# A change to a kernel

A Trainium2 kernel in raw Bass. Each change is traced through the code before it is run; then its result is given, and at the end why.

## The inputs

From the reference program:

~~~python
kernel_name = 'mk_macaron_d1_jaxref_r8_037da5'
~~~

The reference program's inputs, by name, type and shape:

~~~text
L0_attn_hidden_states: float32 [16, 256, 128]
L0_attn_W_qkv: float32 [128, 512]
L0_attn_W_g: float32 [128, 256]
L0_attn_W_proj: float32 [256, 128]
L0_attn_decay: float32 [8]
L0_ffn_Wq: float32 [128, 128]
L0_ffn_bq: float32 [128]
L0_ffn_Wk: float32 [128, 128]
L0_ffn_bk: float32 [128]
L0_ffn_Wv: float32 [128, 128]
L0_ffn_bv: float32 [128]
L0_ffn_Wo: float32 [128, 128]
L0_ffn_bo: float32 [128]
L0_ffn_router_w: float32 [128, 1]
L0_ffn_router_b: float32 [1]
L0_ffn_W1: float32 [4, 128, 512]
L0_ffn_b1: float32 [4, 512]
L0_ffn_W2: float32 [4, 512, 128]
L0_ffn_b2: float32 [4, 128]
L0_ffn_ln1_g: float32 [128]
L0_ffn_ln1_b: float32 [128]
L0_ffn_ln2_g: float32 [128]
L0_ffn_ln2_b: float32 [128]
~~~

## The kernel

This version passes the check below. Parts that the changes do not touch are left out, as marked.

~~~python
import numpy as np
import concourse.bass as bass
from concourse import mybir
from contextlib import ExitStack
FP32 = mybir.dt.float32
FP32R = mybir.dt.float32r
INT32 = mybir.dt.int32
BF16 = mybir.dt.bfloat16
ALU = mybir.AluOpType
ACT = mybir.ActivationFunctionType
AX = mybir.AxisListType
P = 128
BATCH, SEQ, DM = 16, 256, 128
TT = SEQ // P
LN_EPS = 1e-5
NH, HD = 16, 8
GROUPS, GH = 4, 4
NE, DFF = 4, 512
CHUNKS = NE * DFF // P
CPE = DFF // P
SCALE = HD ** -0.5
RH, RK, RV, RGROUPS = 8, 16, 32, 4
QK_DIM, V_DIM, SCALE_BASE, GN_EPS = 128, 256, 512.0, 1e-5
MAGIC = 0x5F3759DF
TILE = 256
TILES = BATCH + NE - 1
SEEN = 11
# ... lines 28 to 34 stand in the diff
RING = 8
ROW = 2 * DM + 1
XT_RING = 9
VC = 32
# ... lines 39 to 60 left out
def rotary_tables():
    f = np.float32
    half = QK_DIM // 2
# ... lines 64 to 66 left out
    inv_freq = f(1.0) / f(10000.0) ** (np.arange(half, dtype=f) / f(half))
    angle = pos[:, None] * inv_freq[None, :]
    sin, cos = np.sin(angle), np.cos(angle)
    sign = np.tile(np.array([-1.0, 1.0], f), half)[:, None]
# ... lines 71 to 74 left out
def constants():
# ... lines 76 to 84 left out
    tile_rows = np.tile(np.arange(TILES, dtype=np.float32) * TILE, (P, 1))
# ... lines 86 to 92 left out
def packed(A):
    A = dict(A)
    columns = A.pop("W_qkv").T
    A["W_qkv"] = np.concatenate([spread_heads(columns[0:QK_DIM]), spread_heads(columns[QK_DIM:2 * QK_DIM]), columns[2 * QK_DIM:]], 0).T
    A["Wo"] = pair_heads(A["Wo"])
    A["w_att"] = np.concatenate([A.pop(n) for n in ("Wq", "Wk", "Wv", "Wo")], 1)
    A["bias_rows"] = np.concatenate([A.pop("b1").reshape(CHUNKS, P), A.pop("bq")[None], A.pop("bk")[None], pair_heads(A["bv"])[None]], 0)
    A["vecs"] = np.concatenate([A.pop(n).reshape(-1) for n in ("bv", "bo", "ln1_g", "ln1_b", "ln2_g", "ln2_b", "router_w", "router_b")])
    return A
def wait(eng, sem, value):
    if isinstance(value, int) and value <= 0:
        return
    eng.wait_ge(sem, value)
def build(nc, A):
    ctx = ExitStack()
    with ctx:
        def sb(name, shape, dt=FP32):
            return ctx.enter_context(nc.sbuf_tensor(name, shape, dt))
        def sem(name):
            return ctx.enter_context(nc.semaphore(name))
        xs = sb("xs", [P, BATCH, TT, DM])
        rows = sb("rows", [P, BATCH, TT, ROW])
        x1_all, resid, row_token = rows[:, :, :, 0:DM], rows[:, :, :, DM:2 * DM], rows[:, :, :, 2 * DM:ROW]
        stage = rows[:].rearrange("p b t c -> p (b t c)")[:, 0:2048]
        n_att = P + 1 + GH * HD + GH
        n_tri = n_att + TT * NE
        n_row = n_tri + P + TT * NE
        n_tok = n_row + TILES + NE
        small = sb("small", [P, n_tok + BATCH * TT + NE + 2])
        tokens = small[:, n_tok:n_tok + BATCH * TT].rearrange("p (b t a) -> p b t a", t=TT, a=1)
        tri = small[:, n_tri:n_tri + P]
        start_counts = small[:, n_tri + P:n_row]
        tile_rows, round_up = small[0:1, n_row:n_row + TILES], small[0:1, n_row + TILES:n_row + TILES + NE]
        round_down = small[0:1, n_tok + BATCH * TT:n_tok + BATCH * TT + NE]
        parity = small[:, n_tok + BATCH * TT + NE:]
        ident, ones_col = small[:, 0:P], small[:, P:P + 1]
        sel_att = small[:, P + 1:n_att]
        eidx = small[:, n_att:n_tri].rearrange("p (t e) -> p t e", t=TT)
        ident_r = sb("ident_r", [P, P], FP32R)
# ... lines 132 to 142 stand in the diff
        bv_b, bo_b, g1_b, b1_b, g2_b, b2_b, rw_b = (vecs[:, n * P:(n + 1) * P] for n in range(7))
        rb_b = vecs[:, 7 * P:7 * P + 1]
        eps_col = sb("eps_col", [P, 1])
        half_root = sb("half_root", [P, 16])
# ... lines 147 to 149 left out
        s_nat = sb("s_nat", [P, TT, DM])
# ... lines 151 to 167 left out
        token_bufs = sb("token_bufs", [P, 9, TT, DM])
        y1, n1, xt1, rprod = (token_bufs[:, n] for n in range(4))
        bv_rep = token_bufs[:, 8, 0, :]
        probs_flat = probs[:].rearrange("p r t q -> p (r t q)")
        xs_flat = xs[:].rearrange("p b t d -> p (b t d)")
        hid = xs_flat[:, 0:2048].rearrange("p (n c q) -> p n c q", n=2, c=CPE)
# ... lines 174 to 179 stand in the diff
        pos_f = sb("pos_f", [P, TT, NE])
        pos_all = sb("pos_all", [P, BATCH, TT], INT32)
        tick = sb("tick", [1, 128])
        tl_i = sb("tl_i", [1, 2, NE], INT32)
        tl_f = sb("tl_f", [1, 2, NE])
        tl_g = sb("tl_g", [1, 3, TILES])
        tl_r = sb("tl_r", [1, 2, TILES])
        tile_at = sb("tile_at", [1, 2, TILES], INT32)
        te_i = sb("te_i", [1, 2, NE], INT32)
        te_f = sb("te_f", [1, 2, NE])
        te_g = sb("te_g", [1, 3, EARLY])
        te_r = sb("te_r", [1, 2, EARLY])
# ... lines 192 to 194 left out
        later_rows = sb("later_rows", [1, TILES])
# ... lines 196 to 214 left out
        wproj = sb("wproj", [P, 2, DM])
# ... lines 216 to 243 left out
        x_mid = nc.dram_tensor("x_mid", (BATCH * SEQ, DM), FP32, kind="Internal").ap()
        w_pack = nc.dram_tensor("w_pack", (NE, P, PACK), FP32, kind="Internal").ap()
        decay_rows = nc.dram_tensor("decay_rows", (RH, P, 513), FP32, kind="Internal").ap()
        duo = [ctx.enter_context(nc.psum_tensor(f"duo{n}", [P, 1024], FP32)) for n in range(4)]
        bank = [duo[n // 2][:, (n % 2) * 512:(n % 2) * 512 + 512] for n in range(8)]
        score_duo, prob_duo = duo[0], duo[1]
        score_bank, prob_bank = bank[0:2], bank[2:4]
        pv_bank, bank_a, bank_b, bank_c = bank[4], bank[5], bank[6], bank[7]
        ld_x, ld_xs, ld_xr, ld_b, ld_a, ld_c = sem("ld_x"), sem("ld_xs"), sem("ld_xr"), sem("ld_b"), sem("ld_a"), sem("ld_c")
        ld_w, ld_e, ld_r, ld_d, sel_ready = sem("ld_w"), sem("ld_e"), sem("ld_r"), sem("ld_d"), sem("sel_ready")
        set_dve, set_pe, set_act, set_pool, set_prow, set_scr = sem("set_dve"), sem("set_pe"), sem("set_act"), sem("set_pool"), sem("set_prow"), sem("set_scr")
        prep_ln, ln1, ln2 = sem("prep_ln"), sem("ln1"), sem("ln2")
        seed = {"ln2": sem("seed_ln2")}
        neg_mean = {"prep": sem("neg_mean_prep"), "ln1": sem("neg_mean_ln1")}
        ln_sem = {"prep": prep_ln, "ln1": ln1, "ln2": ln2}
        sT_ps, sT_ready = sem("sT_ps"), sem("sT_ready")
        qk_ps, hi_ready, lo_ready = sem("qk_ps"), sem("hi_ready"), sem("lo_ready")
        v_ps, v_ready, va_ready, vb_ready = sem("v_ps"), sem("v_ready"), sem("va_ready"), sem("vb_ready")
        resid_ready, last_scaled = sem("resid_ready"), sem("last_scaled")
        ex_ps, ex_ready = sem("ex_ps"), sem("ex_ready")
        score_ps, max_done, m_ps, q2_ready = sem("score_ps"), sem("max_done"), sem("m_ps"), sem("q2_ready")
        prob_ps, exp_done, pv_done = sem("prob_ps"), sem("exp_done"), sem("pv_done")
        un_ready, att_ps, att_ready = sem("un_ready"), sem("att_ps"), sem("att_ready")
        attT_ps, attT_ready, wo_ps, y1_ready = sem("attT_ps"), sem("attT_ready"), sem("wo_ps"), sem("y1_ready")
        x1_ready, router, pos_ps, pos_ready, sorted_out = sem("x1_ready"), sem("router"), sem("pos_ps"), sem("pos_ready"), sem("sorted_out")
# ... lines 269 to 277 stand in the diff
        rqk_ps, rot_ready, rqk_ready, heads_ready = sem("rqk_ps"), sem("rot_ready"), sem("rqk_ready"), sem("heads_ready")
        rv_ps, rv_ready, z_ps, th_ready, gz_ready = sem("rv_ps"), sem("rv_ready"), sem("z_ps"), sem("th_ready"), sem("gz_ready")
        rs_ps, ret_ready, ro_ps = sem("rs_ps"), sem("ret_ready"), sem("ro_ps")
        oT_ready, on_ps, sq_ready, on_ready = sem("oT_ready"), sem("on_ps"), sem("sq_ready"), sem("on_ready")
        yr_ready, yT_ps, yT_ready, pr_ps, xr_done = sem("yr_ready"), sem("yT_ps"), sem("yT_ready"), sem("pr_ps"), sem("xr_done")
        block = ctx.enter_context(nc.Block())
# ... lines 284 to 301 left out
        def slots(first, last):
            return range(first, last + 1)
        def at(b, base):
            return bass.ds(b - base, 1)
# ... lines 306 to 309 left out
        def is_last(b, base):
            return isinstance(b, int) and b == base + BATCH - 1
        def drained(i, base):
# ... lines 313 to 318 stand in the diff
            return pv_bank if k < EARLY else bank[4 + k % 2]
        def heads_bank(b):
            return bank[5] if final(b) else bank[6]
        def tokens_bank(b):
            return bank[4] if final(b) else bank[6]
        def output_bank(b):
            return (bank[7] if b == BATCH - 3 else bank[2]) if late(b) else bank[4]
        @block.sync
        def _(sp):
            xv = A["x"].rearrange("b (t p) d -> p b t d", p=P)
            sp.dma_start(xs[:, 0:2], xv[:, 0:2]).then_inc(ld_x, 16)
            sp.dma_start(bias_rows, A["bias_rows"]).then_inc(ld_b, 16)
            sp.dma_start(small[:], A["c_small"]).then_inc(ld_b, 16)
            sp.dma_start(w_att[:].rearrange("p n d -> p (n d)"), A["w_att"]).then_inc(ld_a, 16)
# ... lines 333 to 338 stand in the diff
            sp.dma_start(sinT[:].rearrange("p a t -> p (a t)"), A["c_sin"]).then_inc(ld_r, 16)
            sp.dma_start(wqkv[:], A["W_qkv"]).then_inc(ld_r, 16)
            sp.dma_start(wg[:], A["W_g"]).then_inc(ld_r, 16)
            sp.dma_start(wproj[:], A["W_proj"].rearrange("(a p) d -> p a d", p=P)).then_inc(ld_r, 16)
            sp.dma_start(dec[:, 0:1], A["decay"].rearrange("(h a) -> h a", a=1)).then_inc(ld_r, 16)
            sp.wait_ge(set_zero, 2)
            def clear_rows(n):
# ... lines 346 to 365 stand in the diff
            def experts(ph):
                first = ph * TILES
                def row_of(k):
# ... lines 369 to 371 left out
                def load_x(k):
                    n = first + k
# ... lines 374 to 377 left out
                    if k == EARLY:
                        sp.wait_ge(sorted_out, (ph + 1) * 16 * (BATCH - SEEN) * TT)
                    sp.dma_start(xt[k % XT_RING], x_sorted[ph][bass.ds(row, TILE), :].rearrange("(t p) c -> p t c", p=P)).then_inc(xt_in[n % XT_RING], 16)
                def load_w(k):
                    n = first + k
                    wait(sp, up_ps, 4 * (n - 2))
# ... lines 384 to 391 stand in the diff
                    load_w(k)
                for k in range(3, EARLY):
                    load_x(k)
                    load_w(k)
                sp.wait_ge(tiles_ready, (ph + 1) * TILE_STEPS)
                load_x(EARLY)
                load_w(EARLY)
                load_x(EARLY + 1)
                for k in range(EARLY + 1, TILES):
                    if k + 1 < TILES:
                        load_x(k + 1)
                    load_w(k)
                for n in range(3):
                    sp.wait_ge(yo_out[n], 32 * ((first + TILES - 1 - n) // 3 + 1))
            experts(0)
            xm = x_mid.rearrange("(b t p) d -> p b t d", t=TT, p=P)
# ... lines 408 to 414 stand in the diff
            pe.wait_ge(ld_b, N_LDB)
            pe.transpose(bank_a[:, 0:CHUNKS + 3], bias_rows, ident[0:CHUNKS + 3, 0:CHUNKS + 3]).then_inc(set_pe, 1)
            turn = {}
# ... lines 418 to 421 left out
            idle_turns(2, bank[3])
# ... lines 423 to 443 left out
            def expand(b, g):
# ... lines 445 to 447 left out
                for n in range(2):
                    half = o[:, n * SEQ:(n + 1) * SEQ]
                    pe.matmul(half, sel_r[:, g, 2 * n, :], qk_hi[:, n, :], start=True, stop=False)
                    last = pe.matmul(half, sel_r[:, g, 2 * n + 1, :], qk_lo[:, n, :], start=False, stop=True)
# ... lines 452 to 460 left out
            def score_burst(b, h, b2, h2, first, second, turned=None):
                if first:
# ... lines 463 to 465 left out
                if second:
                    if h2 % GH == 0:
                        pe.wait_ge(q2_ready, b2 * 4 + h2 // GH + 1)
                    if turned == 1:
                        pe.wait_ge(max_done, (b2 + 1) * (NH // 2))
                    wait(pe, exp_done, b2 * (NH // 2) + h2 // 2 - (1 if turned else 0))
                banks = score_bank if turned is not None and turned % 2 else prob_bank
                for t in range(TT):
                    for n in range(2):
                        if first:
# ... lines 476 to 478 left out
                    for n in range(2):
                        if second:
                            last = shifted_part(b2, h2 + n, t, banks)
# ... lines 482 to 490 left out
            def weigh_values(b, g):
# ... lines 492 to 498 left out
                half, second = g // 2, g % 2
                into = pv_bank[:, half * SEQ:(half + 1) * SEQ]
                for t in range(TT):
                    for j in range(GH):
                        first = P * second + VC * j
                        last = pe.matmul(into[32 * j:32 * j + 32, :], v_st[:, half, t, first:first + VC], probs[:, (g * GH + j) % RING, t, :],
                                         start=(t == 0 and not second), stop=(t == TT - 1 and second == 1), skip_group_check=True)
                last.then_inc(pv_done, 1)
            def att_to_tokens(b):
                pe.wait_ge(un_ready, b * 2 + 2)
                o = take("b", att_ready, b + 1)
                for t in range(TT):
                    for half in range(2):
                        last = pe.transpose(o[:, (2 * t + half) * P:(2 * t + half + 1) * P], att_un[:, half, t * P:(t + 1) * P], ident[:])
# ... lines 513 to 543 left out
            def tiles(ph):
                first, base = ph * TILES, ph * BATCH
                def x_to_dims(k):
                    n = first + k
                    pe.wait_ge(xt_in[n % XT_RING], 16 * (n // XT_RING + 1))
                    if k == 0:
# ... lines 550 to 556 stand in the diff
                def up(k):
                    n = first + k
# ... lines 559 to 568 stand in the diff
                        pe.wait_ge(early_ready, ph * EARLY_STEPS + 13)
                        pe.wait_ge(un_ready, 2 * (base + BATCH))
                    if k == EARLY:
                        pe.wait_ge(tiles_ready, (ph + 1) * TILE_STEPS)
                    e = pe.value_load(tile_at[0:1, 1, k:k + 1], min_val=0, max_val=NE - 1)
                    pe.wait_ge(h_ready, 4 * n + 4)
                    wait(pe, z_ready, n if k <= EARLY else n - 1)
                    for t in range(TT):
                        for c in range(CPE):
                            last = pe.matmul(sum_bank(k)[:, t * P:(t + 1) * P], hid[:, n % 2, c, t * P:(t + 1) * P],
                                             w2[:, bass.ds(e * CPE + c, 1), :], start=(c == 0), stop=(c == CPE - 1))
                    last.then_inc(down_ps, 1)
                return x_to_dims, up, down
            def experts(ph, attend):
                base = ph * BATCH
                x_to_dims, up, down = tiles(ph)
                attend(base + 16, slots(0, 4))
                if ph == 0:
                    pe.wait_ge(ld_e, N_LDE)
# ... lines 588 to 609 left out
                for k in range(5, TILES + 1):
                    if k + 1 < TILES:
                        x_to_dims(k + 1)
                    if k < TILES:
                        up(k)
                    down(k - 1)
            def phase(base):
# ... lines 617 to 619 left out
                def body(i, part=range(PAIRS)):
# ... lines 621 to 626 left out
                    for p in part:
# ... lines 628 to 636 left out
                        if isinstance(i, int) and i == base and p in FIRST_IDLE[base // BATCH]:
                            idle_turns(FIRST_IDLE[base // BATCH][p], bank[3] if p < 5 else pv_bank)
# ... lines 639 to 684 left out
            def retention():
# ... lines 686 to 688 left out
                def queries_keys(b):
                    pe.wait_ge(rT_ready, b + 1)
                    for n in range(2):
                        pe.matmul(bank[7][:, n * SEQ:(n + 1) * SEQ], wqkv[:, n * P:(n + 1) * P], sT[:], start=True, stop=True)
                    wait(pe, rv_ready, b)
                    for n in range(2):
                        last = pe.matmul(bank[5][:, n * SEQ:(n + 1) * SEQ], wqk_sw[:, n * P:(n + 1) * P], sT[:], start=True, stop=True)
                    last.then_inc(rqk_ps, 1)
                def out_to_tokens(b):
# ... lines 698 to 700 left out
                    for t in range(TT):
                        for half in range(2):
                            last = pe.transpose(tokens_bank(b)[:, (2 * t + half) * P:(2 * t + half + 1) * P],
                                                outT[:, half, t * P:(t + 1) * P], ident[:])
                    last.then_inc(on_ps, 1)
                def scores(b, n):
                    pe.wait_ge(heads_ready, b * 3 + 2 + n)
                    wait(pe, ret_ready, b * 4 + 2 * n)
                    for j in range(4):
                        rows_j = slice(32 * j, 32 * j + 32)
                        pe.matmul(bank[j][:, 0:256], k_heads[rows_j, n, 0:P], q_heads[rows_j, :], start=True, stop=True)
                    for j in range(4):
                        rows_j = slice(32 * j, 32 * j + 32)
                        last = pe.matmul(bank[j][:, 256:384], k_heads[rows_j, n, P:2 * P], q_heads[rows_j, P:2 * P], start=True, stop=True)
                    last.then_inc(rs_ps, 1)
                def gates(b):
                    wait(pe, xr_done, b - 3)
                    for t in range(TT):
                        last = pe.matmul(bank[4][:, t * SEQ:(t + 1) * SEQ], sT[:, t * P:(t + 1) * P], wg[:], start=True, stop=True)
# ... lines 720 to 732 left out
                def gated_to_dims(b):
# ... lines 734 to 742 left out
                    for half in range(2):
                        for t in range(TT):
                            last = pe.transpose(output_bank(b)[:, (2 * half + t) * P:(2 * half + t + 1) * P],
                                                y_ret[:, t, half * P:(half + 1) * P], ident[:])
                    last.then_inc(yT_ps, 1)
                def values(b):
                    pe.wait_ge(rot_ready, b * 2 + 2)
                    for t in range(TT):
                        last = pe.matmul(bank[5][:, t * SEQ:(t + 1) * SEQ], sT[:, t * P:(t + 1) * P], wv_cen[:], start=True, stop=True)
                    last.then_inc(rv_ps, 1)
                def to_dims(b):
                    pe.wait_ge(rln, b * 8 + 8)
                    wait(pe, rot_ready, b * 2 - 1)
                    for t in range(TT):
                        last = pe.transpose(bank[7][:, t * P:(t + 1) * P], s_nat[:, t, :], ident[:])
                    last.then_inc(rT_ps, 1)
                def project(b):
                    pe.wait_ge(yT_ready, b + 1)
                    for t in range(TT):
                        for half in range(2):
                            last = pe.matmul(output_bank(b)[:, t * P:(t + 1) * P], yT[:, half, t * P:(t + 1) * P], wproj[:, half, :],
                                             start=(half == 0), stop=(half == 1))
# ... lines 765 to 794 left out
            idle_turns(1, bank[3])
# ... lines 796 to 799 left out
            idle_turns(6, bank[3])
# ... lines 801 to 803 left out
            idle_turns(4, bank[3])
# ... lines 805 to 813 left out
            pe.wait_ge(yo_ready, TILES)
            idle_turns(32, bank[3])
# ... lines 816 to 836 left out
        @block.scalar
        def _(act):
            act.preload_act_table_set("natural_log_exp_and_others")
            act.wait_ge(set_pe, 1)
            act.activation(bias_cols[:], bank_a[:, 0:CHUNKS + 3], ACT.Copy).then_inc(set_act, 1)
# ... lines 842 to 848 left out
            def out_sT(b):
                act.wait_ge(sT_ps, b + 1)
                wait(act, v_ps, b)
                act.activation(sT[:], bank_b[:, 0:SEQ], ACT.Copy).then_inc(sT_ready, 1)
# ... lines 853 to 858 left out
            def out_v(b):
                act.wait_ge(v_ps, b + 1)
                wait(act, vb_ready, b)
                act.activation(v_nat[:].rearrange("p a t d -> p t a d"), bank_b[:, 0:SEQ].rearrange("p (t a d) -> p t a d", t=TT, a=2), ACT.Copy).then_inc(v_ready, 1)
# ... lines 863 to 867 left out
            def shift_q(b, g):
                act.wait_ge(m_ps, b * 4 + g + 1)
                wait(act, prob_ps, (b - 1) * (NH // 2) + 2 * g + 2)
                act.activation(q2_st[:, g, :], (bank_a, bank_a, bank_c, bank_a)[g][:, 0:SEQ], ACT.Copy).then_inc(q2_ready, 1)
# ... lines 872 to 878 left out
            def out_pv(b, half):
                act.wait_ge(pv_done, b * GROUPS + 2 * half + 2)
                if half == 0:
                    wait(act, att_ps, b)
                act.activation(att_un[:, half, :], pv_bank[:, half * SEQ:(half + 1) * SEQ], ACT.Copy).then_inc(un_ready, 1)
            def out_attT(b, base):
                act.wait_ge(attT_ps, b + 1)
                wait(act, wo_ps, b)
                act.activation(attT[:], (bank_b if is_last(b, base) else bank_c)[:, 0:SEQ], ACT.Copy).then_inc(attT_ready, 1)
            def tiles(ph):
                first = ph * TILES
                def copy_x(k):
# ... lines 891 to 897 stand in the diff
                    for c in range(CPE):
                        act.wait_ge(up_ps, 4 * n + c + 1)
                        act.activation(hid[:, n % 2, c, :], bank[c][:, 0:SEQ], ACT.Relu,
                                       bias=wside[:, n % 3, c:c + 1]).then_inc(h_ready, 1)
                def normal(k):
                    n = first + k
                    act.wait_ge(ln2, n * 8 + 8)
                    wait(act, yo_ready, n - 1)
                    for t in range(TT):
                        last = act.activation(zn[:, n % 2, t, :], z[:, n % 3, t, :], ACT.Identity, bias=drop[:, n % 2, t:t + 1], scale=unit[:, n % 2, t:t + 1])
                    last.then_inc(zn_ready, 1)
                return copy_x, relu, normal
            def experts(ph, attend):
                base, first = ph * BATCH, ph * TILES
                copy_x, relu, normal = tiles(ph)
# ... lines 913 to 920 left out
                seeds(first, "ln2")
# ... lines 922 to 924 left out
                seeds(first + 1, "ln2")
# ... lines 926 to 928 left out
                for k in range(4, TILES + 2):
                    if k + 1 < TILES:
                        copy_x(k + 1)
                    seeds(first + k - 2, "ln2")
                    if k < TILES:
# ... lines 934 to 969 left out
            def retention():
                act.wait_ge(x_back[0], 16)
                def out_tokens(b):
# ... lines 973 to 976 left out
                    act.activation(nrm, tokens_bank(b)[:].rearrange("p (t v) -> p t v", t=TT), ACT.Copy).then_inc(on_ready, 1)
                def gate_tanh(b):
                    act.wait_ge(z_ps, b + 1)
                    wait(act, gz_ready, b)
                    act.activation(tanh_z, bank[4][:].rearrange("p (t v) -> p t v", t=TT), ACT.Tanh, scale=0.5).then_inc(th_ready, 1)
                def out_gated(b):
                    act.wait_ge(yT_ps, b + 1)
                    wait(act, pr_ps, b)
                    act.activation(yT, output_bank(b)[:].rearrange("p (a t) -> p a t", a=2), ACT.Copy).then_inc(yT_ready, 1)
                def part_heads(b):
                    act.wait_ge(rqk_ready, b + 1)
                    wait(act, rs_ps, b * 2)
                    act.activation(q_heads[:], qk[:, 0, :], ACT.Copy).then_inc(heads_ready, 1)
                    for n in range(2):
                        act.activation(k_heads[:, n, :], qk[:, 1, :], ACT.Copy, scale=parity[:, n:n + 1]).then_inc(heads_ready, 1)
                def out_heads(b):
                    act.wait_ge(ro_ps, b * 2 + 2)
                    wait(act, on_ps, b)
                    act.activation(outT, heads_bank(b)[:].rearrange("p (a t) -> p a t", a=2), ACT.Copy).then_inc(oT_ready, 1)
                def out_values(b):
                    act.wait_ge(rv_ps, b + 1)
                    wait(act, ro_ps, b * 2)
                    act.activation(v_ret, bank[5][:].rearrange("p (t v) -> p t v", t=TT), ACT.Copy).then_inc(rv_ready, 1)
                def out_dims(b):
# ... lines 1001 to 1003 left out
                    act.activation(sT[:], bank[7][:, 0:SEQ], ACT.Copy).then_inc(rT_ready, 1)
# ... lines 1005 to 1046 left out
        @block.vector
        def _(dve):
# ... lines 1049 to 1052 left out
            dve.memset(took_to[:, NE:NE + 1], float(EARLY * TILE)).then_inc(set_dve, 1)
# ... lines 1054 to 1085 left out
            def layer_norm(b, which, src, dst, tiles=range(TT)):
                s, done = ln_scratch[which], ln_sem[which]
                for t in tiles:
# ... lines 1089 to 1106 left out
            def split_qk(b):
                for n in range(2):
# ... lines 1109 to 1111 left out
                    dve.scalar_tensor_tensor(qk_lo[:, n, :], bank_b[:, n * SEQ:(n + 1) * SEQ], bias_cols[:, CHUNKS + n:CHUNKS + n + 1],
                                             qk_hi[:, n, :].bitcast(FP32), ALU.add, ALU.subtract).then_inc(lo_ready, 1)
            def maximum(b, h):
# ... lines 1115 to 1118 left out
                rows = mx[:, g % 2, :, :].rearrange("p t (j c) -> p j t c", c=32)[:, j:j + 2, :, 3 * HD]
                with nc.allow_low_precision(reason="any shift near the maximum cancels in the softmax"):
                    dve.tensor_reduce(rows, score_duo[:].rearrange("p (n t k) -> p n t k", n=2, t=TT),
# ... lines 1122 to 1138 left out
            def last_scale(b):
                s = ln_scratch["ln1"]
                dve.wait_ge(ln1, b * 8 + 4)
                for t in range(TT):
                    dve.scalar_tensor_tensor(n1[:, t, :], y1[:, t, :], s["mv"][:, t, 0:1], g1_b, ALU.subtract, ALU.mult).then_inc(last_scaled, 1)
# ... lines 1144 to 1149 left out
            def route(b, base, n):
# ... lines 1151 to 1165 left out
                elif n == 5:
                    step = dve.tensor_tensor(rint[:, 2, :], rint[:, 0, :], rint[:, 1, :], ALU.subtract)
# ... lines 1168 to 1187 left out
            def early_table(ph, n):
# ... lines 1189 to 1204 left out
                elif n in (6, 7, 8):
                    e = n - 6
                    step = dve.tensor_scalar(te_g[:, e, :], tile_rows[:, 0:EARLY], last[:, e:e + 1], jump[:, e:e + 1], ALU.is_ge, ALU.mult)
                elif n == 9:
                    step = dve.tensor_tensor(te_r[:, 0, :], tile_rows[:, 0:EARLY], te_g[:, 0, :], ALU.add)
                elif n == 10:
                    step = dve.tensor_tensor(te_r[:, 1, :], te_r[:, 0, :], te_g[:, 1, :], ALU.add)
                elif n == 11:
                    step = dve.tensor_tensor(tile_at[:, 0, 0:EARLY], te_r[:, 1, :], te_g[:, 2, :], ALU.add)
                elif n == 12:
                    step = dve.tensor_scalar(tile_at[:, 1, 0:EARLY], tile_at[:, 0, 0:EARLY], 12, None, ALU.logical_shift_right)
                elif n == 13:
                    step = dve.tensor_scalar(took_to[:, 1:NE], last[:, 0:NE - 1], float(EARLY * TILE), None, ALU.min)
                elif n == 14:
                    step = dve.tensor_tensor(took[:], took_to[:, 1:NE + 1], took_to[:, 0:NE], ALU.subtract)
                elif n == 15:
                    step = dve.scalar_tensor_tensor(skip[:, 0:NE - 1], took[:, 1:NE], float(REGION), took[:, 0:NE - 1], ALU.add, ALU.subtract)
                else:
                    step = dve.tensor_scalar(later_rows[:, 0:TILES - EARLY], tile_rows[:, 0:TILES - EARLY], took_to[:, 1:2], None, ALU.add)
                step.then_inc(early_ready, 1)
            def tile_table(ph, part):
                up_to, n_tiles = tl_i[:, 0, :], tl_i[:, 1, :]
                jump, last = tl_f[:, 0, :], tl_f[:, 1, :]
                slot, left = tile_rows[:, 0:TILES - EARLY], slice(EARLY, TILES)
                for n in part:
# ... lines 1230 to 1237 left out
                    elif n == 2:
                        step = dve.scalar_tensor_tensor(last, n_tiles, float(TILE), took[:], ALU.mult, ALU.subtract)
# ... lines 1240 to 1246 left out
                    elif n == 9:
                        step = dve.tensor_tensor(tl_r[:, 0, left], later_rows[:, 0:TILES - EARLY], tl_g[:, 0, left], ALU.add)
# ... lines 1249 to 1253 left out
                        step = dve.tensor_scalar(tile_at[:, 1, left], tile_at[:, 0, left], 12, None, ALU.logical_shift_right)
                    elif n == 13:
                        step = dve.tensor_scalar(tile_at[:, 1, left], tile_at[:, 1, left], NE - 1, None, ALU.min)
# ... lines 1257 to 1262 stand in the diff
                    dve.wait_ge(xb_ready, n + 1)
                    dve.tensor_tensor(z[:, n % 3], sum_bank(k)[:, 0:SEQ].rearrange("p (t d) -> p t d", t=TT), xb[:, n % 3], ALU.add).then_inc(z_ready, 1)
                    dve.wait_ge(z_ready, n + 1)
                    layer_norm(n, "ln2", lambda t: z[:, n % 3, t, :], None)
                    dve.wait_ge(ln2, n * 8 + 2)
                    layer_norm_moments(n, "ln2")
                def moments(k):
                    n = first + k
                    for part in range(4):
                        layer_norm_end(n, "ln2", part)
                def finish(k):
                    n = first + k
                    dve.wait_ge(zn_ready, n + 1)
                    dve.tensor_tensor(zn[:, n % 2], zn[:, n % 2], g2_b.unsqueeze(1).to_broadcast([P, TT, P]), ALU.mult).then_inc(zg_ready, 1)
# ... lines 1277 to 1286 stand in the diff
                add_ffn(0)
                attend(base + 17, slots(3, 4))
                moments(0)
                attend(base + 17, slots(5, 5))
                add_ffn(1)
# ... lines 1292 to 1294 left out
                moments(1)
                add_ffn(2)
                attend(base + 18, slots(1, 3))
                attend(base + 18, slots(4, 7))
                finish(0)
                moments(2)
                add_ffn(3)
# ... lines 1302 to 1307 stand in the diff
                    if k == 5:
                        finish(2)
                    finish(k - 2)
# ... lines 1311 to 1371 left out
            def retention():
# ... lines 1373 to 1379 left out
                def normalized(b, t):
# ... lines 1381 to 1383 left out
                    dve.tensor_scalar(s_nat[:, t, :], xs[:, at(b, 0), t, :], mv_r[:, t, 0:1],
                                      rs["rln"]["v"][:, t:t + 1], ALU.subtract, ALU.mult).then_inc(rln, 1)
                def rotate(b, n):
# ... lines 1387 to 1389 left out
                    dve.tensor_tensor((rot_a, rot_b)[n], bank[7 - 2 * n][:].rearrange("p (a t) -> p a t", a=2),
                                      (cosT, sinT)[n][:], ALU.mult).then_inc(rot_ready, 1)
                def gate(b):
                    dve.wait_ge(th_ready, b + 1)
                    dve.scalar_tensor_tensor(rows[:, at(b, 0), :, 0:SEQ], tanh_z, 1.0, bank[4][:].rearrange("p (t v) -> p t v", t=TT),
# ... lines 1395 to 1455 left out
            dve.tensor_copy(sel_r[:].rearrange("p g k m -> p (g k m)"), stage[:, 0:2048]).then_inc(sel_ready, 1)
# ... lines 1457 to 1485 left out
        @block.gpsimd
        def _(pool):
# ... lines 1488 to 1493 left out
            def v_place(half, cols):
                blocks = v_st[:, half, :, :].rearrange("p t (a x) -> p (t a) x", a=2)
                return blocks[:, :, 0:GH * VC].rearrange("p n (j c) -> p n j c", c=VC)[:, :, :, cols]
            def fills():
                pool.memset(v_st[:], 0.0).then_inc(set_pool, 1)
                pool.wait_ge(set_pool, 2)
                for half in range(2):
                    last = pool.memset(v_place(half, slice(HD, HD + 1)), 1.0)
# ... lines 1502 to 1504 left out
                pool.memset(blank.rearrange("p (n c) -> p n c", c=ROW)[:, :, 2 * DM:ROW], 1.0).then_inc(set_zero, 1)
# ... lines 1506 to 1532 left out
            def place_v(b, half):
                if half == 0:
                    pool.wait_ge(v_ready, b + 1)
                wait(pool, pv_done, (b - 1) * GROUPS + 2 + 2 * half)
                src = v_nat[:, half, :, :].rearrange("p t (a j d) -> p (t a) j d", a=2, j=GH)
                pool.tensor_tensor(v_place(half, slice(0, HD)), src, ones_wide[:, 0:GH, :].unsqueeze(1).to_broadcast([P, 2 * TT, GH, HD]), ALU.mult).then_inc((va_ready, vb_ready)[half], 1)
# ... lines 1539 to 1555 left out
            def sort_out(b, base, bursts=None):
# ... lines 1557 to 1563 left out
                for t in range(TT):
                    if bursts is not None:
                        pool.wait_ge(prob_ps, bursts + t)
# ... lines 1567 to 1572 stand in the diff
                        place_v(i, 0)
                    if live(i, base) and live(i - 4, base):
                        sort_out(i - 4, base, (i - 1) * (NH // 2) + 6)
                    if live(i + 2, base):
# ... lines 1577 to 1586 left out
                    elif live(i - 2, base):
                        rstd(i - 2, "ln1")
                        wait(pool, x1_ready, (i - 2) * 2)
                        normalise(i - 2, "ln1", lambda t: y1[:, t, :], lambda t: n1[:, t, :], i - 1 - base // BATCH)
                        make_x1(i - 2, base)
                        route_product(i - 2, base)
# ... lines 1593 to 1599 stand in the diff
                    if live(i - 3, base) and not live(i + 1, base):
                        sort_out(i - 3, base)
                return body
            def tiles(ph):
                first = ph * TILES
                def add_b2(k, finished=None):
                    n = first + k
                    if finished is not None:
                        pool.wait_ge(yo_ready, first + finished + 1)
                    pool.wait_ge(xt_in[n % XT_RING], 16 * (n // XT_RING + 1))
                    pool.wait_ge(wt_in[n % 3], 32 * (n // 3 + 1))
                    wait(pool, z_ready, n - 2)
                    pool.tensor_tensor(xb[:, n % 3], xt[k % XT_RING][:, :, 0:DM], wide(wside[:, n % 3, CPE:]), ALU.add).then_inc(xb_ready, 1)
                def deliver(k, awaited=False):
                    n = first + k
                    if not awaited:
                        pool.wait_ge(yo_ready, n + 1)
                        beat()
                    home = x_mid if ph == 0 else A["out"].rearrange("b s d -> (b s) d")
                    for t in range(TT):
                        pool.indirect_dma_start(home, bass.IndirectOffsetOnAxis(xt[k % XT_RING][:, t, 2 * DM:ROW].bitcast(INT32), 0),
                                                yo[:, n % 3, t, :], None, bounds_check=BATCH * SEQ - 1, oob_is_err=False).then_inc(yo_out[n % 3], 16)
                return add_b2, deliver
            def experts(ph, attend):
                base = ph * BATCH
                add_b2, deliver = tiles(ph)
# ... lines 1626 to 1635 left out
                for k in range(5, TILES):
                    add_b2(k, k - 3)
                    deliver(k - 3, True)
                for k in range(TILES - 3, TILES):
                    deliver(k)
            def retention():
# ... lines 1642 to 1648 left out
                def gated(b):
# ... lines 1650 to 1652 left out
                    pool.tensor_tensor(y_ret, nrm, rows[:, at(b, 0), :, 0:SEQ], ALU.mult).then_inc(yr_ready, 1)
# ... lines 1654 to 1685 left out
INPUTS = {
# ... lines 1687 to 1689 left out
    "L0_ffn_router_b": "router_b", "L0_ffn_W1": "W1", "L0_ffn_b1": "b1", "L0_ffn_W2": "W2", "L0_ffn_b2": "b2",
    "L0_ffn_ln1_g": "ln1_g", "L0_ffn_ln1_b": "ln1_b", "L0_ffn_ln2_g": "ln2_g", "L0_ffn_ln2_b": "ln2_b",
}
def kernel(**inputs):
# ... lines 1694 to 1701 left out
    aps["out"] = nc.dram_tensor("out", (BATCH, SEQ, DM), FP32, kind="ExternalOutput").ap()
# ... lines 1703 to 1705 left out
~~~

## The check

Each version is built for the chip and then run in the instruction-level simulator with its race detector on. The run must end, and the outputs must be finite and agree with the reference within bounds. A version can fail by a data race, a semaphore race, a deadlock, NaN or inf, wrong values, a read of memory that it has not written, or a refusal by the build. The simulator fills memory that was never written with NaN and refuses most reads of bytes that still belong to an earlier tile.

## Change 1, to the kernel above

~~~diff
--- before.py
+++ after.py
@@ -28,7 +28,8 @@
 EARLY = SEEN - NE + 1
 REGION = BATCH * SEQ
 ROWS = NE * REGION + 8 * P
-PACK = CPE + DM
+PACK = 2 * DFF + CPE + DM
+WHOLE = 6
 TILE_STEPS = 14
 EARLY_STEPS = 17
 PAIRS = NH // 2
@@ -132,11 +133,13 @@
         sel_r = sb("sel_r", [P, GROUPS, 4, P], FP32R)
         w_att = sb("w_att_sb", [P, 4, P])
         wq, wk, wv, wo = (w_att[:, n, :] for n in range(4))
-        wbuf = sb("wbuf", [P, 3, DFF])
+        wbuf = sb("wbuf", [P, 3, 2 * DFF], FP32R)
+        wplain = sb("wplain", [P, 3, DFF])
         wside = sb("wside", [P, 3, CPE + DM])
         w2 = sb("w2", [P, CHUNKS, P])
         dm = sb("dm", [P, RH, 384])
         dm_flat = dm[:].rearrange("p h n -> p (h n)")
+        w1_stage = dm_flat[:, 0:2048]
         bias_rows = dm_flat[0:CHUNKS + 3, 2048:2176]
         bias_cols = sb("bias_cols", [P, CHUNKS + 3])
         vecs = sb("vecs_sb", [P, 7 * P + 1])
@@ -174,6 +177,8 @@
         xb = xs_flat[:, 2816:3584].rearrange("p (n t d) -> p n t d", n=3, t=TT)
         zn, yo = token_bufs[:, 4:6], token_bufs[:, 6:9]
         x_dims = sb("x_dims", [P, 2, SEQ])
+        x_hi = sb("x_hi", [P, 2, SEQ], FP32R)
+        x_lo = sb("x_lo", [P, 2, SEQ], FP32R)
         tri_b = sb("tri_b", [P, P], BF16)
         ones_b = sb("ones_b", [P, P], BF16)
         counts = sb("counts", [P, TT, NE], BF16)
@@ -269,9 +274,9 @@
         early_ready, sorted_early = sem("early_ready"), sem("sorted_early")
         cnt_ps, tiles_ready, x_back, row_ready, tokens_set = sem("cnt_ps"), sem("tiles_ready"), [sem(f"x_back{n}") for n in range(2)], sem("row_ready"), sem("tokens_set")
         set_zero, rows_zero = sem("set_zero"), [sem(f"rows_zero{n}") for n in range(2)]
-        pk_out = sem("pk_out")
+        pk_hi, pk_ready, pk_half, pk_out = sem("pk_hi"), sem("pk_ready"), sem("pk_half"), sem("pk_out")
         xt_in, wt_in, yo_out = [sem(f"xt_in{n}") for n in range(XT_RING)], [sem(f"wt_in{n}") for n in range(3)], [sem(f"yo_out{n}") for n in range(3)]
-        xT_ps, xd_ready, xb_ready = sem("xT_ps"), sem("xd_ready"), sem("xb_ready")
+        xT_ps, xd_ready, xlo_ready, xb_ready = sem("xT_ps"), sem("xd_ready"), sem("xlo_ready"), sem("xb_ready")
         up_ps, h_ready, down_ps, z_ready, zn_ready, zg_ready, yo_ready = sem("up_ps"), sem("h_ready"), sem("down_ps"), sem("z_ready"), sem("zn_ready"), sem("zg_ready"), sem("yo_ready")
         rln, gn, set_bv, rsum_ready = sem("rln"), sem("gn"), sem("set_bv"), sem("rsum_ready")
         rT_ps, rT_ready = sem("rT_ps"), sem("rT_ready")
@@ -313,6 +318,8 @@
             return isinstance(i, int) and i == base + BATCH
         def ahead(i, base):
             return isinstance(i, int) and i < base
+        def lo_count(ph, k):
+            return ph * (TILES - WHOLE) + k - WHOLE + 1
         def rows_bank(k):
             return bank_c if k < EARLY else bank[6 + k % 2]
         def sum_bank(k):
@@ -333,6 +340,7 @@
             sp.dma_start(stage[:, 0:2048], A["c_sel_ffn"]).then_inc(ld_c, 16)
             sp.dma_start(vecs[:], A["vecs"].partition_broadcast(P)).then_inc(ld_w, 16)
             sp.dma_start(xs[:, 2:4], xv[:, 2:4]).then_inc(ld_xs, 16)
+            sp.dma_start(w1_stage.rearrange("p (e n) -> p e n", e=NE), A["W1"].rearrange("e d n -> d e n")).then_inc(ld_e, 16)
             sp.dma_start(w2[:].rearrange("p (e c) n -> p e c n", e=NE), A["W2"].rearrange("e (c p) n -> p e c n", p=P)).then_inc(ld_e, 16)
             sp.dma_start(xs[:, 4:BATCH], xv[:, 4:BATCH]).then_inc(ld_xr, 16)
             sp.dma_start(cosT[:].rearrange("p a t -> p (a t)"), A["c_cos"]).then_inc(ld_r, 16)
@@ -346,20 +354,25 @@
                 sp.dma_start(x_sorted[n].rearrange("(p n) c -> p (n c)", p=P).rearrange("p (n w) -> p n w", w=8 * ROW),
                              blank.unsqueeze(1).to_broadcast([P, ROWS // (8 * P), 8 * ROW])).then_inc(rows_zero[n], 16)
             for e in range(NE):
-                sp.dma_start(w_pack[e, :, CPE:PACK], A["b2"][e].partition_broadcast(P)).then_inc(pk_out, 16)
+                sp.dma_start(w_pack[e, :, 2 * DFF + CPE:PACK], A["b2"][e].partition_broadcast(P)).then_inc(pk_out, 16)
             sp.wait_ge(set_act, 1)
-            sp.dma_start(w_pack[:, :, 0:CPE].rearrange("e p n -> p e n"),
+            sp.dma_start(w_pack[:, :, 2 * DFF:2 * DFF + CPE].rearrange("e p n -> p e n"),
                          bias_cols[:, 0:CHUNKS].rearrange("p (e n) -> p e n", e=NE)).then_inc(pk_out, 16)
             sp.wait_ge(ld_r, 6 * 16)
             clear_rows(0)
+            sp.wait_ge(pk_ready, 1)
+            sp.dma_start(w_pack[0:2, :, 0:2 * DFF].rearrange("e p n -> p e n"), wbuf[:, 0:2, :].bitcast(FP32)).then_inc(pk_half, 16)
             sp.wait_ge(set_pe, 1)
             sp.wait_ge(set_prow, 1)
             sp.dma_start(decay_rows[:, :, 0:384], prow[:].unsqueeze(1).to_broadcast([RH, P, 384])).then_inc(set_scr, 16)
             sp.wait_ge(set_scr, 16)
+            sp.wait_ge(pk_ready, 2)
+            sp.dma_start(w_pack[2:4, :, 0:2 * DFF].rearrange("e p n -> p e n"), wbuf[:, 0:2, :].bitcast(FP32)).then_inc(pk_half, 16)
             for n, width in ((0, 256), (256, 128)):
                 moved = bass.AP(tensor=decay_rows.tensor, offset=P, ap=[[512, P], [P * 513, RH], [1, width]])
                 sp.dma_start(dm[:, :, n:n + width], moved).then_inc(ld_d, 16)
             clear_rows(1)
+            sp.wait_ge(pk_half, 32)
             sp.wait_ge(pk_out, 16 * (NE + 1))
             for n in range(2):
                 sp.wait_ge(rows_zero[n], 16)
@@ -384,8 +397,11 @@
                     wait(sp, h_ready, 4 * (n - 2))
                     wait(sp, xb_ready, n - 2)
                     e = expert_of(k)
-                    sp.dma_start(wbuf[:, n % 3, :], A["W1"][bass.ds(e, 1), :, :].rearrange("e d n -> d (e n)")).then_inc(wt_in[n % 3], 16)
-                    sp.dma_start(wside[:, n % 3, :], w_pack[bass.ds(e, 1), :, :].rearrange("e p n -> p (e n)")).then_inc(wt_in[n % 3], 16)
+                    if k < WHOLE:
+                        sp.dma_start(wplain[:, n % 3, :], A["W1"][bass.ds(e, 1), :, :].rearrange("e d n -> d (e n)")).then_inc(wt_in[n % 3], 16)
+                    else:
+                        sp.dma_start(wbuf[:, n % 3, :].bitcast(FP32), w_pack[bass.ds(e, 1), :, 0:2 * DFF].rearrange("e p n -> p (e n)")).then_inc(wt_in[n % 3], 16)
+                    sp.dma_start(wside[:, n % 3, :], w_pack[bass.ds(e, 1), :, 2 * DFF:PACK].rearrange("e p n -> p (e n)")).then_inc(wt_in[n % 3], 16)
                 sp.wait_ge(early_ready, ph * EARLY_STEPS + 13)
                 for k in range(3):
                     load_x(k)
@@ -408,7 +424,7 @@
             sp.dma_start(xs[:, 0:2], xm[:, 0:2]).then_inc(x_back[0], 16)
             sp.dma_start(xs[:, 2:BATCH], xm[:, 2:BATCH]).then_inc(x_back[1], 16)
             experts(1)
-        N_LDB, N_LDE = 2 * 16, 16
+        N_LDB, N_LDE = 2 * 16, 2 * 16
         SET_ATT, SET_DVE = 6, 29
         @block.tensor
         def _(pe):
@@ -550,7 +566,11 @@
                         pe.wait_ge(y1_ready, base + BATCH - 1)
                     if k == EARLY:
                         pe.wait_ge(y1_ready, base + BATCH)
-                    wait(pe, xd_ready, n if k < EARLY else n - 1)
+                    held = k - 1 if k < EARLY else k - 2
+                    if held < WHOLE:
+                        wait(pe, xd_ready, first + held + 1)
+                    else:
+                        pe.wait_ge(xlo_ready, lo_count(ph, held))
                     for t in range(TT):
                         last = pe.transpose(rows_bank(k)[:, t * P:(t + 1) * P], xt[k % XT_RING][:, t, 0:DM], ident[:])
                     last.then_inc(xT_ps, 1)
@@ -559,10 +579,20 @@
                     if k == 0:
                         pe.wait_ge(exp_done, (base + BATCH) * PAIRS)
                     pe.wait_ge(wt_in[n % 3], 32 * (n // 3 + 1))
-                    pe.wait_ge(xd_ready, n + 1)
+                    if k < WHOLE:
+                        pe.wait_ge(xd_ready, n + 1)
+                    else:
+                        pe.wait_ge(xlo_ready, lo_count(ph, k))
                     for c in range(CPE):
                         wait(pe, h_ready, 4 * (n - 1) + c + 1)
-                        pe.matmul(bank[c][:, 0:SEQ], wbuf[:, n % 3, c * P:(c + 1) * P], x_dims[:, n % 2, :], start=True, stop=True).then_inc(up_ps, 1)
+                        o = bank[c][:, 0:SEQ]
+                        hi, lo = (wbuf[:, n % 3, m * DFF + c * P:m * DFF + (c + 1) * P] for m in range(2))
+                        if k < WHOLE:
+                            pe.matmul(o, wplain[:, n % 3, c * P:(c + 1) * P], x_dims[:, n % 2, :], start=True, stop=True).then_inc(up_ps, 1)
+                        else:
+                            pe.matmul(o, lo, x_hi[:, n % 2, :], start=True, stop=False)
+                            pe.matmul(o, hi, x_lo[:, n % 2, :], start=False, stop=False)
+                            pe.matmul(o, hi, x_hi[:, n % 2, :], start=False, stop=True).then_inc(up_ps, 1)
                 def down(k):
                     n = first + k
                     if k == 0:
@@ -891,7 +921,7 @@
                     n = first + k
                     act.wait_ge(xT_ps, n + 1)
                     wait(act, up_ps, 4 * (n - 1))
-                    act.activation(x_dims[:, n % 2, :], rows_bank(k)[:, 0:SEQ], ACT.Copy).then_inc(xd_ready, 1)
+                    act.activation((x_dims if k < WHOLE else x_hi)[:, n % 2, :], rows_bank(k)[:, 0:SEQ], ACT.Copy).then_inc(xd_ready, 1)
                 def relu(k):
                     n = first + k
                     wait(act, down_ps, n - 1)
@@ -1257,6 +1287,11 @@
                     step.then_inc(tiles_ready, 1)
             def tiles(ph):
                 first = ph * TILES
+                def split_x(k):
+                    n = first + k
+                    dve.wait_ge(xd_ready, n + 1)
+                    dve.wait_ge(up_ps, 4 * (n - 1))
+                    dve.tensor_tensor(x_lo[:, n % 2, :], rows_bank(k)[:, 0:SEQ], x_hi[:, n % 2, :].bitcast(FP32), ALU.subtract).then_inc(xlo_ready, 1)
                 def add_ffn(k):
                     n = first + k
                     dve.wait_ge(down_ps, n + 1)
@@ -1277,10 +1312,10 @@
                     wait(dve, yo_out[n % 3], 32 * (n // 3))
                     dve.wait_ge(zg_ready, n + 1)
                     dve.tensor_tensor(yo[:, n % 3], zn[:, n % 2], xt[k % XT_RING][:, :, DM:2 * DM], ALU.add).then_inc(yo_ready, 1)
-                return add_ffn, moments, finish
+                return split_x, add_ffn, moments, finish
             def experts(ph, attend):
                 base = ph * BATCH
-                add_ffn, moments, finish = tiles(ph)
+                split_x, add_ffn, moments, finish = tiles(ph)
                 attend(base + 16, slots(0, 5))
                 attend(base + 16, slots(6, 7))
                 attend(base + 17, slots(0, 2))
@@ -1302,6 +1337,8 @@
                 tile_table(ph, range(TILE_STEPS))
                 finish(1)
                 for k in range(5, TILES + 2):
+                    if k + 1 < TILES:
+                        split_x(k + 1)
                     moments(k - 2)
                     if k <= TILES:
                         add_ffn(k - 1)
@@ -1567,6 +1604,19 @@
                         beat()
                     pool.indirect_dma_start(x_sorted[b // BATCH], bass.IndirectOffsetOnAxis(pos_all[:, b - base, t:t + 1], 0),
                                             rows[:, b - base, t, :], None).then_inc(sorted_early if b - base < SEEN else sorted_out, 16)
+            def pack(half):
+                if half == 0:
+                    pool.wait_ge(ld_e, N_LDE)
+                else:
+                    pool.wait_ge(pk_half, 16)
+                for n in range(2):
+                    block = w1_stage[:, (2 * half + n) * DFF:(2 * half + n + 1) * DFF]
+                    pool.tensor_copy(wbuf[:, n, 0:DFF], block).then_inc(pk_hi, 1)
+                for n in range(2):
+                    block = w1_stage[:, (2 * half + n) * DFF:(2 * half + n + 1) * DFF]
+                    pool.wait_ge(pk_hi, 2 * half + n + 1)
+                    last = pool.tensor_tensor(wbuf[:, n, DFF:2 * DFF], block, wbuf[:, n, 0:DFF].bitcast(FP32), ALU.subtract)
+                last.then_inc(pk_ready, 1)
             def phase(base):
                 def body(i):
                     if live(i, base):
@@ -1593,7 +1643,10 @@
                         own_row(i - 2, base)
                     if live(i, base):
                         place_v(i, 1)
+                    if i == 1:
+                        pack(0)
                     if i == 3:
+                        pack(1)
                         pool.wait_ge(sel_ready, 1)
                         pool.tensor_copy(row_token.bitcast(INT32), tokens.bitcast(INT32)).then_inc(tokens_set, 1)
                         pool.wait_ge(tokens_set, 1)
~~~

### Trace

1. The hunks in order.
   - Constants: `PACK` = 1024+4+128 = 1156, `WHOLE = 6`.
   - SBUF: `wbuf` becomes [P,3,1024] FP32R. `wplain` [P,3,512], `x_hi` and `x_lo` [P,2,256] FP32R are added. `w1_stage` is columns 0:2048 of `dm_flat`.
   - Semaphores: `pk_hi`, `pk_ready`, `pk_half`, `xlo_ready`, and the helper `lo_count`.
   - SP: W1 goes into `w1_stage` on `ld_e`. `w_pack` offsets move. Two DMAs take `wbuf[:, 0:2]` to `w_pack`. `load_w` branches on `k < WHOLE`. `N_LDE` = 32.
   - PE: the `held` guard in `x_to_dims`; three matmuls in `up` for k ≥ 6.
   - ACT: `copy_x` writes `x_dims` or `x_hi`.
   - DVE: `split_x`, called first in each trip of the loop from k=5.
   - Pool: `pack(0)` at i == 1, `pack(1)` at i == 3.

2. `w_pack` columns: hi/lo 0:1024, bias 1024:1028, b2 1028:1156. The `wside` load takes 1024:1156, which is 132 = CPE+DM. The wide load takes 0:1024, the width of a `wbuf` slot. Block e of `w1_stage` is columns e·512; half h, n selects e = 2h+n, and the two DMAs write `w_pack[0:2]` and `[2:4]`. Every expert is covered, hi in 0:512 and lo in 512:1024, and `up` slices m·DFF+c·P the same way.

3. Does `w1_stage` share bytes with something live? `bias_rows` is 2048:2176, disjoint. The decay DMAs write `dm[:, :, n:n + width]` later, but SP passes `sp.wait_ge(pk_ready, 2)` first, and `pk_ready` reaches 2 only when the last subtraction of `pack(1)` completes. Each Q7 core takes its instructions in order and an instruction completes when all eight cores have, so that last increment covers the n=0 subtraction too. What else the omitted lines place in `dm` is not visible.

4. `pack` by hand. Half 0 waits `ld_e` ≥ 32, the full sum of the two DMAs on it, so no partial count can satisfy it. The copies raise `pk_hi` to 1 and 2, and the waits are 1 and 2. Half 1 raises it to 3 and 4, with waits 3 and 4. Half 1 overwrites `wbuf[:, 0:2]` only after `pk_half` 16, when the first store has finished reading. The second store is issued only after `pk_ready` 2, which itself follows that wait, so the two increments of `pk_half` never overlap. Operands are SBUF, and GPSIMD touches no PSUM here.

5. Can SP and Pool lock? SP blocks on `pk_ready` 1, needing Pool's body(1). Pool's body(3) blocks on `pk_half` 16, which SP issues directly after `pk_ready` 1, before its `set_prow` wait. SP's next wait on Pool is `pk_ready` 2. So the chain runs Pool(1), SP, Pool(3), SP with no cycle. The large loads on SP and `clear_rows(0)` come before the first block. `clear_rows(1)` now comes later, and it targets `x_sorted[1]` of phase 1. SP's `load_x` comes only after all of this, as before. Body(1) must be called with a Python integer; the loop header is left out, but `if i == 3` is already relied on in the same function.

6. Is `w_pack` complete before the first dynamic read? SP waits `pk_half` 32 and `pk_out` 16·5 before `experts(0)`; b2 is four DMAs and bias is one, so 80 is the full sum.

7. Weight slots. `load_w(k)` waits `up_ps` ≥ 4(n-2), so tile n-3 has finished. With k ≥ 6, `up_ps` rises on the third matmul, which is last on PE. First `wbuf` use: n=6, slot 0, after the pack stores. In phase 1, k=0 gives n=19 in `wplain` slot 1, last read by tile 4; k=6 gives n=25 in `wbuf` slot 1, with tile 22 long past. `wt_in` still gets 32 per tile on either branch.

8. `xlo_ready` counts. DVE's loop runs k from 5 to 20, so `split_x` covers tiles 6..18, which is 13 = TILES-WHOLE. `lo_count(0,6)` = 1, `lo_count(0,18)` = 13, `lo_count(1,6)` = 14. They agree.

9. PSUM reuse, now that DVE reads `rows_bank(k)` after ACT.
   - k=6: bank 7, `held` 5, `xd_ready` ≥ 6.
   - k=7: bank 7 again, `held` 6, waits `xlo_ready` 1, so DVE has left.
   - k=8: bank 6, `held` 6. k=9: bank 7, `held` 7, the bank's last user. k=10: bank 6, `held` 8.
   - k=0 of phase 1: `held` -1, `xd_ready` ≥ 19; `up(18)` on PE had already waited `xlo_ready` 13, so DVE's read was done.
   ACT and DVE on one bank: `split_x` waits `xd_ready` n+1, so ACT's read of that tile has ended, and the next transpose to that bank waits for DVE. No collision appears.

10. x slots. ACT writes `x_hi[n%2]` after `up_ps` 4(n-1), so tile n-2's matmuls are done. These followed `xlo_ready` for n-2, so DVE's read of `x_hi` is done too. `x_lo` has the same `up_ps` guard in `split_x`. PE at k ≥ 6 waits `xlo_ready`, which implies `xd_ready`.

11. Does placing `split_x(k+1)` first on DVE stall the ring? Trip k=5: `split_x(6)` needs `copy_x(6)` and `up_ps` 20, that is `up(4)`. PE reaches `x_to_dims(6)` after `up(4)` and `down(3)`; `down(3)` waits `z_ready` 3, from `add_ffn(2)`, already past. ACT reaches `copy_x(6)` at the head of its k=5 trip, after its k=4 trip; its `normal` lines there are left out, and an index of k-2 fits the loop bound, needing `moments(2)`, which DVE did before the loop. Middle trip k=10: `split_x(11)` needs `up(9)` and `copy_x(11)`; PE passes `down(8)`, which needs `z_ready` 8, given by `add_ffn(7)` at DVE trip 8. `x_to_dims(11)` needs `xlo_ready` of tile 9, from trip 8. Last: `split_x(18)` at k=17; trips 18 to 20 have none. Every need points backwards.

12. Arithmetic. lo·hi, hi·lo, hi·hi accumulate in one bank per c with `start` only on the first; the dropped lo·lo is tiny. Each lo is the original minus the rounded hi, read by `.bitcast(FP32)`. `hi, lo` unpack from m=0,1 correctly. DVE's subtraction has one PSUM input. Both matmul operands are FP32R.

13. Build. `wbuf` is filled by a DMA viewed as FP32 on both sides, so no cast is asked of an HWDGE queue. Whether the builder objects to FP32R weights filled that way, the Trainium skill does not say. SBUF grows by 12,288 + 4,096 bytes per partition; the total cannot be formed from the printed lines.

14. Nothing found fails. The riskiest new access is DVE's second read of `rows_bank(k)`, closed by `pe.wait_ge(xlo_ready, lo_count(ph, held))`. What remains open is space and hidden aliases of `dm`. The forecast is a pass.

Verdict before the run: it passes the check (chance of passing: 77 in 100).

### Result

The version passed the check. It also gave the right result on a Trainium2 chip.

## Why change 1 passed

A near version failed with a data race:

~~~text
RaceCondition: Single-core race (core 0)
READ(rows) without proper synchronization with prior op WRITE(rows) which is Pool instruction #43, but this READ is only synchronized with Pool instructions through #42.
Prior Instruction I-12419 :  PL TensorTensor wait:S[prep_ln]>=32 out=[dt.float32@rows_set+1670:[[8224, 128], [257, 2], [1, 128]]] in=[dt.float32@s_nat_set:[[256, 128], [1, 256]], dt.float32@vecs_sb_set+128:[[897, 128], [0, 2], [1, 128]]] op=AluOpType.add  update:S[resid_ready]++1
Current Instruction I-12423 :  PL TensorCopy wait:S[ld_e]>=32 out=[dt.float32r@wbuf_set:[[3072, 128], [1, 512]]] in=[dt.float32@rows_set+2048:[[8224, 128], [1, 512]]]  update:S[pk_hi]++1
~~~

From that version to this one:

~~~diff
--- before.py
+++ after.py
@@ -115,5 +115,5 @@
         rows = sb("rows", [P, BATCH, TT, ROW])
         x1_all, resid, row_token = rows[:, :, :, 0:DM], rows[:, :, :, DM:2 * DM], rows[:, :, :, 2 * DM:ROW]
-        stage = rows[:].rearrange("p b t c -> p (b t c)")[:, 0:4096]
+        stage = rows[:].rearrange("p b t c -> p (b t c)")[:, 0:2048]
         n_att = P + 1 + GH * HD + GH
         n_tri = n_att + TT * NE
@@ -140,4 +140,5 @@
         dm = sb("dm", [P, RH, 384])
         dm_flat = dm[:].rearrange("p h n -> p (h n)")
+        w1_stage = dm_flat[:, 0:2048]
         bias_rows = dm_flat[0:CHUNKS + 3, 2048:2176]
         bias_cols = sb("bias_cols", [P, CHUNKS + 3])
@@ -340,5 +341,5 @@
             sp.dma_start(vecs[:], A["vecs"].partition_broadcast(P)).then_inc(ld_w, 16)
             sp.dma_start(xs[:, 2:4], xv[:, 2:4]).then_inc(ld_xs, 16)
-            sp.dma_start(stage[:, 2048:4096].rearrange("p (e n) -> p e n", e=NE), A["W1"].rearrange("e d n -> d e n")).then_inc(ld_e, 16)
+            sp.dma_start(w1_stage.rearrange("p (e n) -> p e n", e=NE), A["W1"].rearrange("e d n -> d e n")).then_inc(ld_e, 16)
             sp.dma_start(w2[:].rearrange("p (e c) n -> p e c n", e=NE), A["W2"].rearrange("e (c p) n -> p e c n", p=P)).then_inc(ld_e, 16)
             sp.dma_start(xs[:, 4:BATCH], xv[:, 4:BATCH]).then_inc(ld_xr, 16)
@@ -366,10 +367,10 @@
             sp.dma_start(decay_rows[:, :, 0:384], prow[:].unsqueeze(1).to_broadcast([RH, P, 384])).then_inc(set_scr, 16)
             sp.wait_ge(set_scr, 16)
+            sp.wait_ge(pk_ready, 2)
+            sp.dma_start(w_pack[2:4, :, 0:2 * DFF].rearrange("e p n -> p e n"), wbuf[:, 0:2, :].bitcast(FP32)).then_inc(pk_half, 16)
             for n, width in ((0, 256), (256, 128)):
                 moved = bass.AP(tensor=decay_rows.tensor, offset=P, ap=[[512, P], [P * 513, RH], [1, width]])
                 sp.dma_start(dm[:, :, n:n + width], moved).then_inc(ld_d, 16)
             clear_rows(1)
-            sp.wait_ge(pk_ready, 2)
-            sp.dma_start(w_pack[2:4, :, 0:2 * DFF].rearrange("e p n -> p e n"), wbuf[:, 0:2, :].bitcast(FP32)).then_inc(pk_half, 16)
             sp.wait_ge(pk_half, 32)
             sp.wait_ge(pk_out, 16 * (NE + 1))
@@ -1610,8 +1611,8 @@
                     pool.wait_ge(pk_half, 16)
                 for n in range(2):
-                    block = stage[:, 2048 + (2 * half + n) * DFF:2048 + (2 * half + n + 1) * DFF]
+                    block = w1_stage[:, (2 * half + n) * DFF:(2 * half + n + 1) * DFF]
                     pool.tensor_copy(wbuf[:, n, 0:DFF], block).then_inc(pk_hi, 1)
                 for n in range(2):
-                    block = stage[:, 2048 + (2 * half + n) * DFF:2048 + (2 * half + n + 1) * DFF]
+                    block = w1_stage[:, (2 * half + n) * DFF:(2 * half + n + 1) * DFF]
                     pool.wait_ge(pk_hi, 2 * half + n + 1)
                     last = pool.tensor_tensor(wbuf[:, n, DFF:2 * DFF], block, wbuf[:, n, 0:DFF].bitcast(FP32), ALU.subtract)
@@ -1647,5 +1648,4 @@
                     if i == 3:
                         pack(1)
-                        pool.wait_ge(pk_ready, 2)
                         pool.wait_ge(sel_ready, 1)
                         pool.tensor_copy(row_token.bitcast(INT32), tokens.bitcast(INT32)).then_inc(tokens_set, 1)
~~~

W1 waits in staging from the load until `pack` has split it. The easiest break was for those bytes to get another writer meanwhile.

In the near version W1 sat at columns 2048:4096 of `rows`, which also holds `resid`. I-12419 writes two runs of 128 from column 1670, at a step of 257: 1670 to 1797 and 1927 to 2054. This is batch 3's residual (3·514 + 128 = 1670). I-12423, the first copy of `pack(0)`, reads 512 columns from 2048, so columns 2048 to 2054 are shared. The copy waits only for `ld_e`, so the message counts it as ordered only through Pool #42, while the write is #43. Apart from the missing order, W1 and the residual wanted the same bytes.

Here `w1_stage = dm_flat[:, 0:2048]` takes W1 out of `rows` and ends where `bias_rows` begins. The decay DMAs also write `dm`, so SP now has `sp.wait_ge(pk_ready, 2)` before them. Pool raises that count on the last subtraction of each half, after the block's last read. The near version's wait on `pk_ready` in Pool's body, ahead of the `row_token` copy, is no longer needed.

The rule, that an access needs an ordering with the earlier write to its bytes, comes from the message; the layout comes from the code.

The trace in hindsight. Step 3 decided it: `w1_stage` is disjoint from `bias_rows`, and `pk_ready` 2 precedes the decay writes. It did not consider `rows`, which this version no longer uses for W1.

Step 1 says `split_x` is "called first in each trip of the loop from k=5". The loop runs k = 5 to 20, and the guard `k + 1 < TILES` admits only 5 to 17; step 11 has it right. Step 7 names the wrong tile for n=25: tile 22 is k=3 of phase 1 and reads `wplain`, and `load_w` waits for exactly that tile, so it is not "long past". The last reader of `wbuf` slot 1 is tile 16, and the conclusion stands.

The other recounted numbers hold: `lo_count` 1, 13 and 14, and growth of 12,288 + 4,096 bytes.

Step 5 leans on the unseen incrementer of `set_prow`, and step 11 on ACT's left-out `normal` calls. The pass settles for the checker space, the FP32R fill by DMA and hidden writers of `dm`; the stated chip run shows only a right result there.

To carry over. When staged weights borrow part of a larger buffer, work out the column ranges of every other writer of that buffer up to the last read. Then find the wait that holds back each later overwrite, as `pk_ready` does for the decay DMAs here.
